# Pairwise bilinear field interactions feeding a small dense network

A Trainium2 kernel in raw Bass, and a series of changes to it. Each change is traced through the code, then its result is given.

Eight tiles of 128 rows are processed; GpSimd gathers 32 embeddings per row into one of two `emb` buffers, and TensorE transposes them and multiplies them by pair kernels, 32 blocks per tile. Blocks and transposes share three PSUM slots `u_ps`: TensorE raises `slot_filled` for each fill, and VectorE raises `slot_emptied` once it has multiplied or copied the slot out. Sixteen straight blocks per tile put their products in the ring `prod_s`, where ScalarE and VectorE sum them along the free dimension. Sixteen turned blocks use the ring `prod_t`, and TensorE sums them into `side_ps` through `pick_sb`, counted by `picked`. Except for the last tile, whose network runs at the end, the sums and the dense columns pass through the network one tile later, with its phases woven between the next tile's blocks and ordered by `side_copied`, `mlp_part` and `logit_mm`.

## The inputs

The reference program's inputs, by name, type and shape:

~~~text
dense_ctx: float32 [1024, 16]
ids: int32 [1024, 32]
tbl_0: float32 [12500, 64]
tbl_1: float32 [125000, 64]
tbl_2: float32 [1000, 64]
tbl_3: float32 [12500, 64]
tbl_4: float32 [12500, 64]
tbl_5: float32 [125000, 64]
tbl_6: float32 [12500, 64]
tbl_7: float32 [125000, 64]
tbl_8: float32 [1000, 64]
tbl_9: float32 [1000, 64]
tbl_10: float32 [1000, 64]
tbl_11: float32 [1000, 64]
tbl_12: float32 [1250, 64]
tbl_13: float32 [1000, 64]
tbl_14: float32 [1250, 64]
tbl_15: float32 [12500, 64]
tbl_16: float32 [1250, 64]
tbl_17: float32 [1000, 64]
tbl_18: float32 [12500, 64]
tbl_19: float32 [1250, 64]
tbl_20: float32 [12500, 64]
tbl_21: float32 [12500, 64]
tbl_22: float32 [1250, 64]
tbl_23: float32 [1000, 64]
tbl_24: float32 [1250, 64]
tbl_25: float32 [1250, 64]
tbl_26: float32 [1000, 64]
tbl_27: float32 [1000, 64]
tbl_28: float32 [1000, 64]
tbl_29: float32 [1000, 64]
tbl_30: float32 [1000, 64]
tbl_31: float32 [1000, 64]
W_top1: float32 [512, 512]
b_top1: float32 [512]
W_top2: float32 [512, 256]
b_top2: float32 [256]
W_top3: float32 [256, 1]
L0_rec_kernel: float32 [64, 496, 64]
~~~

## The kernel

This version passes the check below.

~~~python
from contextlib import ExitStack
from dataclasses import dataclass
import numpy as np
import concourse.bass as bass
from concourse import mybir
F32 = mybir.dt.float32
I32 = mybir.dt.int32
ALU = mybir.AluOpType
ACT = mybir.ActivationFunctionType
AX_X = mybir.AxisListType.X
P = 128
FIELDS = 32
EMBED = 64
BATCH = 1024
DENSE = 16
HID1, HID2 = 512, 256
TILES = BATCH // P
PAIRS = FIELDS * (FIELDS - 1) // 2
HALVES = 2
SLOTS = 8
BANK = SLOTS * EMBED
GROUPS = 4
GROUP = FIELDS // GROUPS
GROUP_PAIRS = GROUP // 2
@dataclass(frozen=True)
class Work:
    lower: tuple
    upper: tuple
    products: tuple
    slots: int = SLOTS
    def pieces(self):
        both = [(0, *p) for p in self.lower], [(1, *p) for p in self.upper]
        return [p for k in range(2) for side in both for p in side[k:k + 1]]
def full(m, c):
    return Work(((m, 0, SLOTS),), ((m, 0, SLOTS),), ((0, SLOTS, SLOTS * c, SLOTS * c),))
def own_first(g):
    m, f = GROUP_PAIRS * g, GROUP * g
    return Work(((m + 1, 0, 3), (m + 2, 3, 4)), ((m + 1, 0, 2), (m + 2, 2, 5)),
                ((0, 2, f, f), (2, 1, f + 3, f + 4), (3, 4, f, f)), 7)
def own_last(g):
    m, f = GROUP_PAIRS * g, GROUP * g
    return Work(((m, 0, 1), (m + 3, 1, 6)), ((m + 3, 0, 7),), ((0, 1, f + 1, f + 6), (1, 6, f, f)), 7)
def plan_blocks():
    def fulls(m):
        return [full(m, c) for c in range(m // GROUP_PAIRS)]
    blocks = [
        own_first(0), own_last(0), *fulls(4), *fulls(5), *fulls(6), own_first(1), *fulls(7), own_last(1),
        *fulls(8), *fulls(9), *fulls(10), own_first(2), *fulls(11), own_last(2),
        *fulls(12), *fulls(13), *fulls(14), own_first(3), *fulls(15)[:2], own_last(3), *fulls(15)[2:]]
    order = "SSTTTSSSTSTTTSST" "TSTTSTSSSTTSSTST"
    plan = list(zip(blocks, [kind == "T" for kind in order], strict=True))
    assert all(len(b.products) == 1 for b, turned in plan if turned)
    return plan
PLAN = plan_blocks()
BLOCKS = [b for b, _ in PLAN]
TURNED = [t for _, t in PLAN]
NB = len(BLOCKS)
NT = sum(TURNED)
NS = NB - NT
K_AT = [EMBED * sum(b.slots for b in BLOCKS[:n]) for n in range(NB + 1)]
T_INDEX = [sum(TURNED[:n]) for n in range(NB)]
S_INDEX = [n - T_INDEX[n] for n in range(NB)]
STRAIGHT_AT = [n for n in range(NB) if not TURNED[n]]
TURNED_AT = [n for n in range(NB) if TURNED[n]]
FIRST_PARTS = [(0, 4), (4, 6), (6, 8), (8, 10), (10, 12), (12, 14), (14, 16)]
SECOND_PARTS = [(0, 4), (4, 8), (8, 12), (12, 16)]
PARTS = [(0, 8), (8, 12), (12, 16)]
def parts_of(t):
    return (FIRST_PARTS, SECOND_PARTS)[t] if t < 2 else PARTS
def part_of(parts, n):
    return next(p for p, (_, stop) in enumerate(parts) if max(piece[0] for piece in BLOCKS[n].lower) < stop)
LOW = SLOTS // 2
ON_DVE = 4
USLOTS = 3
SRING = 8
H0S = 3
YS = 2
TRING = 13
EMBS = 2
FIRST_GATHERS = {10: ("turn", 0), 12: ("u", 0), 14: ("u", 1), 16: ("turn", 1), 18: ("u", 2), 20: ("u", 3),
                 21: ("turn", 2), 22: ("u", 4), 23: ("u", 5), 24: ("u", 6), 25: ("turn", 3), 26: ("u", 7),
                 27: ("u", 8), 28: ("u", 9), 29: ("turn", 4), 30: ("u", 10), 31: ("u", 11)}
SECOND_GATHERS = [
    ("u", 12), ("u", 13), ("u", 14), ("u", 15), ("turn", 5), ("u", 16), ("u", 17), ("u", 18), ("u", 19), ("u", 20),
    ("turn", 6), ("u", 21), ("u", 22), ("u", 24), ("u", 25), ("pick", 1), ("u", 26), ("u", 27), ("pick", 5),
    ("u", 28), ("u", 29), ("u", 30), ("u", 31)]
THIRD_FROM = 9
def places(n):
    b = BLOCKS[n]
    found = []
    for half, side in enumerate((b.lower, b.upper)):
        with_k = {at + d: 2 * m + half for m, at, w in side for d in range(w)}
        other = {p[0] + d: p[2 + half] + d for p in b.products for d in range(p[1])}
        found += [(half * SLOTS + s, with_k[s], other[s]) for s in range(b.slots)]
    return found
def act_slots(n):
    return [s for s, _, _ in places(n)][:HALVES * BLOCKS[n].slots - ON_DVE]
ACT_COLUMN = [sum(len(act_slots(k)) for k in range(n) if not TURNED[k]) for n in range(NB)]
ON_ACT = sum(len(act_slots(n)) for n in range(NB) if not TURNED[n])
STRAIGHT = ON_ACT + NS * ON_DVE
S_CHUNKS = (STRAIGHT + DENSE) // P
T_CHUNKS = NT * HALVES * SLOTS // P
DIRECT_FROM = 3
PHASES_AT = {7: 0, 9: 1, 10: 2, 12: 3, 17: 4, 19: 5}
RELU_AT = {0: (10, 0), 1: (17, 0)}
PHASES = len(PHASES_AT)
DIRECT_TO = RELU_AT[1][0] + (RELU_AT[1][1] > 0)
FIRST_DIRECT = ACT_COLUMN[DIRECT_FROM]
STOP_DIRECT = ACT_COLUMN[DIRECT_TO]
LAST_STRAIGHT = max(n for n in range(NB) if not TURNED[n])
LAST_ON_ACT = BLOCKS[LAST_STRAIGHT].slots
LAST_SHARED = ACT_COLUMN[LAST_STRAIGHT] + LAST_ON_ACT
CHUNKS = S_CHUNKS + T_CHUNKS
QUAD = 32
PICK = T_CHUNKS * P
assert (STRAIGHT + DENSE) % P == 0 and (NT * HALVES * SLOTS) % P == 0 and CHUNKS == 4
def sum_place(b, half, d):
    return d % T_CHUNKS, QUAD * (half * HALVES + d // T_CHUNKS), b
def pair_row(i, j):
    i, j = min(i, j), max(i, j)
    return i * (2 * FIELDS - i - 1) // 2 + j - i - 1
def w1_rows():
    rows = [None] * (T_CHUNKS * P)
    for n in range(NB):
        if TURNED[n]:
            for s, j, i in places(n):
                chunk, quad, place = sum_place(T_INDEX[n], s // SLOTS, s % SLOTS // 2)
                rows[chunk * P + quad + 2 * place + s % 2] = pair_row(i, j)
    straight = [n for n in range(NB) if not TURNED[n]]
    rows += [pair_row(i, j) for n in straight for s, i, j in places(n) if s in act_slots(n)]
    rows += [pair_row(i, j) for n in straight for s, i, j in places(n) if s not in act_slots(n)]
    return rows + list(range(PAIRS, PAIRS + DENSE))
K_PER_LOAD = 2
K_WITH_PART = [4, 6, 8, 10, 12, 14, 16]
FIRST_TURN_AT = {0: 0, 2: 1, 4: 2, 7: 3, 10: 4, 16: 5, 21: 6}
EARLY_TURN_AT = 27
FIRST_EARLY_TURN_AT = 28
SECOND_TURN_AT = {0: 1, 5: 2, 12: 3}
TURN_AT = {4: 1, 12: 2}
def own_turns(t):
    return SECOND_TURN_AT if t == 1 else TURN_AT
def early_turn(t, n):
    return t + 1 < TILES and n == (EARLY_TURN_AT if t else FIRST_EARLY_TURN_AT)
def slot_uses():
    uses = []
    for t in range(TILES):
        for n in range(NB):
            if t == 0 and n in FIRST_TURN_AT:
                uses.append(("turn", 0, FIRST_TURN_AT[n]))
            uses.append(("u", t, n))
            if t > 0 and n in own_turns(t):
                uses.append(("turn", t, own_turns(t)[n]))
            if early_turn(t, n):
                uses.append(("turn", t + 1, 0))
    return uses
SLOT_USE = {use: at for at, use in enumerate(slot_uses())}
def used(t, n):
    return SLOT_USE["u", t, n] + 1
def turned(t, n):
    return SLOT_USE["turn", t, part_of(parts_of(t), n)] + 1
assert all(turned(t, n) < used(t, n) for t in range(TILES) for n in range(NB))
PORTION = NT // 4
LATE_SPREAD_AT, SUMS_AT, LATE_SUMS_AT, SPREAD_AT = 4, 23, 27, 31
SPREAD_COPY_AT, LOGIT_COPY_AT = (4, 9), (21, 6)
LAST_SPREAD_AT = 29
PICKS_AT = [SUMS_AT, LATE_SUMS_AT, SPREAD_AT, LATE_SPREAD_AT]
STEPS = 3
LOGIT = CHUNKS - 1
def build(nc, ids, tables, k_pairs, dense, w1, b1, w2, b2, w3, ident, pick, out):
    with ExitStack() as ctx:
        def sb(name, shape, dt=F32):
            return ctx.enter_context(nc.sbuf_tensor(name, shape, dt))
        def sem(name):
            return ctx.enter_context(nc.semaphore(name))
        k_sb = sb("k_sb", [P, K_AT[NB]])
        emb = [sb(f"emb{u}", [P, FIELDS * EMBED]) for u in range(EMBS)]
        emb_t = [sb(f"emb_t{u}", [P, FIELDS // 2, P]) for u in range(2)]
        prod_s = sb("prod_s", [P, SRING * HALVES * BANK])
        prod_t = [sb(f"prod_t{s}", [P, HALVES * BANK]) for s in range(TRING)]
        h0 = [sb(f"h0_{t}", [P, STRAIGHT + DENSE]) for t in range(H0S)]
        h0_t = sb("h0_t", [P, CHUNKS, P])
        h1_t = sb("h1_t", [P, 4, P])
        h2_t = sb("h2_t", [P, 2, P])
        y_row = sb("y_row", [1, YS * P])
        w1_sb = sb("w1_sb", [P, 4, HID1])
        w2_sb = sb("w2_sb", [P, 4, HID2])
        w3_sb = sb("w3_sb", [P, 2])
        b1_sb = sb("b1_sb", [P, 4])
        b2_sb = sb("b2_sb", [P, 2])
        id_sb = sb("id_sb", [P, P])
        pick_sb = sb("pick_sb", [P, 62])
        ids_sb = sb("ids_sb", [P, TILES, FIELDS], I32)
        pause = sb("pause", [P, (TILES - 1) * FIELDS])
        u_ps = [ctx.enter_context(nc.psum_tensor(f"u_ps{s}", [P, HALVES * BANK], F32)) for s in range(USLOTS)]
        side_ps = ctx.enter_context(nc.psum_tensor("side_ps", [P, 4, P], F32))
        acc_ps = ctx.enter_context(nc.psum_tensor("acc_ps", [P, 4, P], F32))
        mlp_ps = [side_ps[:, :2], acc_ps[:, 2:]]
        first_ids_loaded = sem("first_ids_loaded")
        ids_loaded = sem("ids_loaded")
        id_loaded = sem("id_loaded")
        pick_loaded = sem("pick_loaded")
        weights_loaded = sem("weights_loaded")
        dense_loaded = [sem(f"dense_loaded{b}") for b in range(H0S)]
        first_gathered = [sem(f"first_gathered{p}") for p in range(len(FIRST_PARTS))]
        second_gathered = [sem(f"second_gathered{p}") for p in range(len(SECOND_PARTS))]
        gathered = [[sem(f"gathered{b}_{p}") for p in range(len(PARTS))] for b in range(EMBS)]
        k_loaded = [sem(f"k_loaded{c}") for c in range(K_WITH_PART[-1])]
        slot_filled = sem("slot_filled")
        slot_emptied = sem("slot_emptied")
        summed_v = sem("summed_v")
        summed_a = sem("summed_a")
        acc_copied = sem("acc_copied")
        picked = sem("picked")
        side_spread = sem("side_spread")
        mlp_part = sem("mlp_part")
        acc_emptied = sem("acc_emptied")
        logit_mm = sem("logit_mm")
        side_copied = sem("side_copied")
        last_turned = sem("last_turned")
        last_copied = sem("last_copied")
        last_h1_mm = sem("last_h1_mm")
        last_h1_a = sem("last_h1_a")
        last_h1_v = sem("last_h1_v")
        last_h2_mm = sem("last_h2_mm")
        last_h2_a = sem("last_h2_a")
        last_h2_v = sem("last_h2_v")
        y_copied = sem("y_copied")
        stored = [sem(f"stored{b}") for b in range(YS)]
        last = TILES - 1
        h1_ps = [u_ps[SLOT_USE["u", last, n] % USLOTS][:, half * BANK:half * BANK + P]
                 for n in (NB - 3, NB - 2) for half in range(2)]
        h2_ps = [u_ps[SLOT_USE["u", last, NB - 1] % USLOTS][:, half * BANK:half * BANK + P] for half in range(2)]
        spread_ps = acc_ps[:, 4 - S_CHUNKS:]
        acc = acc_ps[:].rearrange("p c b -> p (c b)")
        def buffer(t, n):
            at = (t * NS + S_INDEX[n]) % SRING
            return prod_s[:, at * HALVES * BANK:(at + 1) * HALVES * BANK]
        block = ctx.enter_context(nc.Block())
        @block.gpsimd
        def _(pool):
            pool.wait_ge(first_ids_loaded, 16)
            for t in range(TILES):
                if t == 1:
                    pool.wait_ge(ids_loaded, 16)
                for f in range(FIELDS):
                    part = next(p for p, (_, stop) in enumerate(parts_of(t)) if f < 2 * stop)
                    arrived = (first_gathered, second_gathered)[t][part] if t < 2 else gathered[t % EMBS][part]
                    if t == 0 and f in FIRST_GATHERS or t == 1 and f < len(SECOND_GATHERS):
                        kind, at = SECOND_GATHERS[f] if t else FIRST_GATHERS[f]
                        if kind == "pick":
                            pool.wait_ge(picked, at + 1)
                        else:
                            pool.wait_ge(slot_emptied, SLOT_USE[kind, 0, at] + 1)
                    elif t > 1 and f == 0:
                        pool.wait_ge(slot_emptied, used(t - 1, THIRD_FROM))
                    if t > 0:
                        nc.gpsimd.memset(pause[:, (t - 1) * FIELDS + f:(t - 1) * FIELDS + f + 1], 0.0)
                    nc.gpsimd.indirect_dma_start(
                        emb[t % EMBS][:, f * EMBED:(f + 1) * EMBED], None, tables[f],
                        bass.IndirectOffsetOnAxis(ap=ids_sb[:, t, f:f + 1], axis=0),
                    ).then_inc(arrived, 16)
        @block.sync
        def _(sp):
            by_tile = ids.rearrange("(t p) f -> p t f", p=P)
            sp.dma_start(ids_sb[:, 0], by_tile[:, 0]).then_inc(first_ids_loaded, 16)
            sp.dma_start(id_sb[:], ident).then_inc(id_loaded, 16)
            sp.dma_start(ids_sb[:, 1:], by_tile[:, 1:]).then_inc(ids_loaded, 16)
            c = 0
            for p, stop in enumerate(K_WITH_PART):
                while c < stop:
                    if c == 1 or (c > 1 and c == K_WITH_PART[p - 1]):
                        first, last = FIRST_PARTS[p]
                        sp.wait_ge(first_gathered[p], 16 * 2 * (last - first))
                    cols = slice(K_AT[c * K_PER_LOAD], K_AT[min((c + 1) * K_PER_LOAD, NB)])
                    sp.dma_start(k_sb[:, cols], k_pairs[:, cols]).then_inc(k_loaded[c], 16)
                    c += 1
            sp.dma_start(pick_sb[:], pick).then_inc(pick_loaded, 16)
            def load_dense(t):
                sp.dma_start(h0[t % H0S][:, STRAIGHT:], dense[bass.ts(t, P), :]).then_inc(dense_loaded[t % H0S], 16)
            for t in range(H0S):
                load_dense(t)
            sp.dma_start(w1_sb[:], w1.rearrange("(c p) n -> p c n", p=P)).then_inc(weights_loaded, 16)
            sp.dma_start(w2_sb[:], w2.rearrange("(c p) n -> p c n", p=P)).then_inc(weights_loaded, 16)
            sp.dma_start(w3_sb[:], w3).then_inc(weights_loaded, 16)
            sp.dma_start(b1_sb[:], b1).then_inc(weights_loaded, 16)
            sp.dma_start(b2_sb[:], b2).then_inc(weights_loaded, 16)
            for t in range(TILES):
                sp.wait_ge(y_copied, t + 1)
                sp.dma_start(out[:, bass.ts(t, P)], y_row[:, bass.ts(t % YS, P)]).then_inc(stored[t % YS], 16)
                if t + H0S < TILES:
                    load_dense(t + H0S)
            for b in range(YS):
                sp.wait_ge(stored[b], 16 * (TILES // YS))
        @block.scalar
        def _(act):
            def sum_block(t, n, first, stop):
                act.wait_ge(slot_emptied, used(t, n))
                product = buffer(t, n)
                here = act_slots(n)[:LAST_ON_ACT] if (t, n) == (last, LAST_STRAIGHT) else act_slots(n)
                for at in range(first, min(stop, len(here))):
                    slot = product[:, here[at] * EMBED:(here[at] + 1) * EMBED]
                    column = ACT_COLUMN[n] + at
                    to = h0[t % H0S] if DIRECT_FROM <= n < DIRECT_TO else acc
                    done = nc.scalar.activation(slot, slot, ACT.Copy, accum_out=to[:, column:column + 1])
                    if at == len(here) - 1:
                        done.then_inc(summed_a, 1)
            def empty_acc(t):
                act.wait_ge(summed_a, t * NS + S_INDEX[DIRECT_FROM])
                nc.scalar.activation(h0[t % H0S][:, :FIRST_DIRECT], acc[:, :FIRST_DIRECT], ACT.Copy).then_inc(acc_emptied, 1)
            def copy_acc(t):
                act.wait_ge(summed_a, (t + 1) * NS)
                stop = ON_ACT if t < last else LAST_SHARED
                nc.scalar.activation(h0[t % H0S][:, STOP_DIRECT:stop], acc[:, STOP_DIRECT:stop], ACT.Copy).then_inc(acc_copied, 1)
            def copy_spread(t):
                act.wait_ge(side_spread, t + 1)
                nc.scalar.activation(h0_t[:], side_ps[:], ACT.Copy).then_inc(side_copied, 1)
            def hidden1(t):
                act.wait_ge(mlp_part, PHASES * t + 4)
                for m in range(4):
                    done = nc.scalar.activation(h1_t[:, m], mlp_ps[m // 2][:, m % 2], ACT.Relu, bias=b1_sb[:, m:m + 1])
                done.then_inc(side_copied, 1)
            def hidden2(t):
                act.wait_ge(mlp_part, PHASES * t + 6)
                for m in range(2):
                    done = nc.scalar.activation(h2_t[:, m], mlp_ps[m][:, 0], ACT.Relu, bias=b2_sb[:, m:m + 1])
                done.then_inc(side_copied, 1)
            def copy_logit(t):
                act.wait_ge(logit_mm, t + 1)
                if t + 1 < TILES:
                    act.wait_ge(picked, (t + 1) * NT + PORTION)
                if t >= YS:
                    act.wait_ge(stored[t % YS], 16 * (t // YS))
                nc.scalar.activation(y_row[:, bass.ts(t % YS, P)], side_ps[0:1, LOGIT], ACT.Copy).then_inc(y_copied, 1)
            for t in range(TILES):
                if t == 1:
                    act.wait_ge(weights_loaded, 80)
                for n in range(NB):
                    if n == DIRECT_FROM:
                        empty_acc(t)
                    begun = 0
                    for step, (at, sums) in ((copy_logit, LOGIT_COPY_AT), (copy_spread, SPREAD_COPY_AT),
                                             (hidden1, RELU_AT[0]), (hidden2, RELU_AT[1])):
                        if t > 0 and at == n:
                            if not TURNED[n] and sums > begun:
                                sum_block(t, n, begun, sums)
                                begun = sums
                            step(t - 1)
                    if not TURNED[n]:
                        sum_block(t, n, begun, HALVES * SLOTS)
                    if t > 0 and n == 0:
                        copy_acc(t - 1)
            copy_acc(last)
            act.wait_ge(picked, TILES * NT)
            nc.scalar.activation(h0_t[:, :T_CHUNKS], side_ps[:, :T_CHUNKS], ACT.Copy).then_inc(last_copied, 1)
            act.wait_ge(last_turned, 1)
            nc.scalar.activation(h0_t[:, T_CHUNKS:], spread_ps, ACT.Copy).then_inc(last_copied, 1)
            for m in (0, 2):
                act.wait_ge(last_h1_mm, m + 1)
                nc.scalar.activation(h1_t[:, m], h1_ps[m], ACT.Relu, bias=b1_sb[:, m:m + 1]).then_inc(last_h1_a, 1)
            act.wait_ge(last_h2_mm, 1)
            nc.scalar.activation(h2_t[:, 0], h2_ps[0], ACT.Relu, bias=b2_sb[:, 0:1]).then_inc(last_h2_a, 1)
            copy_logit(last)
        @block.vector
        def _(dve):
            def copy_turned(t, part):
                at = SLOT_USE["turn", t, part]
                dve.wait_ge(slot_filled, at + 1)
                first, last = parts_of(t)[part]
                turned_half = u_ps[at % USLOTS][:].rearrange("p (h m b) -> p m h b", h=HALVES, b=P // 2)
                nc.vector.tensor_copy(emb_t[t % 2][:, first:last, :].rearrange("p m (h b) -> p m h b", h=HALVES),
                                      turned_half[:, :last - first]).then_inc(slot_emptied, 1)
            def multiply(t, n):
                at = SLOT_USE["u", t, n]
                dve.wait_ge(slot_filled, at + 1)
                u = u_ps[at % USLOTS][:].rearrange("p (h x) -> p h x", h=HALVES)
                if TURNED[n]:
                    at = t * NT + T_INDEX[n]
                    (_, _, i0, _), = BLOCKS[n].products
                    low = emb_t[t % 2][:, i0 // 2:i0 // 2 + LOW, :].rearrange("p k b -> p (k b)")
                    done = nc.vector.tensor_tensor(
                        prod_t[at % TRING][:].rearrange("p (h x) -> p h x", h=HALVES), u,
                        low.unsqueeze(1).to_broadcast([P, HALVES, BANK]), ALU.mult)
                else:
                    at = t * NS + S_INDEX[n]
                    if at >= SRING:
                        dve.wait_ge(summed_a, at - SRING + 1)
                    product = buffer(t, n).rearrange("p (h x) -> p h x", h=HALVES)
                    by_field = emb[t % EMBS][:].rearrange("p (f e) -> p f e", e=EMBED)
                    for s, w, lower, upper in BLOCKS[n].products:
                        cols = slice(s * EMBED, (s + w) * EMBED)
                        if lower == upper:
                            low = emb[t % EMBS][:, lower * EMBED:(lower + w) * EMBED]
                            low = low.unsqueeze(1).to_broadcast([P, HALVES, w * EMBED])
                        else:
                            low = by_field[:, lower:upper + 1:upper - lower]
                        done = nc.vector.tensor_tensor(product[:, :, cols], u[:, :, cols], low, ALU.mult)
                done.then_inc(slot_emptied, 1)
            def sum_two(t, k):
                first, second = STRAIGHT_AT[k], STRAIGHT_AT[k + 1]
                dve.wait_ge(slot_emptied, used(t, second))
                if (t, second) == (last, LAST_STRAIGHT):
                    upper = buffer(t, second)[:, BANK:BANK + (ON_ACT - LAST_SHARED) * EMBED]
                    nc.vector.tensor_reduce(h0[t % H0S][:, LAST_SHARED:ON_ACT],
                                            upper.rearrange("p (n e) -> p n e", e=EMBED), AX_X, ALU.add)
                step = HALVES * BANK + (BLOCKS[second].slots - BLOCKS[first].slots) * EMBED
                start = (t * NS + k) % SRING * HALVES * BANK + (SLOTS + BLOCKS[first].slots - ON_DVE) * EMBED
                column = ON_ACT + k * ON_DVE
                nc.vector.tensor_reduce(h0[t % H0S][:, column:column + 2 * ON_DVE].rearrange("p (k n) -> p k n", k=2),
                                        two_runs(start, step), AX_X, ALU.add).then_inc(summed_v, 1)
            def two_runs(start, step):
                both = prod_s[:, start:start + 2 * step] if start + 2 * step <= SRING * HALVES * BANK else None
                if both is None:
                    both = prod_s[:, start + ON_DVE * EMBED - step:start + ON_DVE * EMBED + step]
                    return both.rearrange("p (k x) -> p k x", k=2)[:, :, step - ON_DVE * EMBED:].rearrange(
                        "p k (n e) -> p k n e", e=EMBED)
                return both.rearrange("p (k x) -> p k x", k=2)[:, :, :ON_DVE * EMBED].rearrange(
                    "p k (n e) -> p k n e", e=EMBED)
            for t in range(TILES):
                for n in range(NB):
                    if t == 0 and n in FIRST_TURN_AT:
                        copy_turned(0, FIRST_TURN_AT[n])
                    multiply(t, n)
                    if t > 0 and n in own_turns(t):
                        copy_turned(t, own_turns(t)[n])
                    if early_turn(t, n):
                        copy_turned(t + 1, 0)
                    if n > 0 and not TURNED[n - 1] and S_INDEX[n - 1] % 2 == 1:
                        sum_two(t, S_INDEX[n - 1] - 1)
                if not TURNED[NB - 1]:
                    sum_two(t, NS - 2)
            dve.wait_ge(weights_loaded, 80)
            for m in (1, 3):
                dve.wait_ge(last_h1_mm, m + 1)
                nc.vector.tensor_scalar(h1_t[:, m], h1_ps[m], b1_sb[:, m:m + 1], 0.0, ALU.add, ALU.max,
                                        ).then_inc(last_h1_v, 1)
            dve.wait_ge(last_h2_mm, 2)
            nc.vector.tensor_scalar(h2_t[:, 1], h2_ps[1], b2_sb[:, 1:2], 0.0, ALU.add, ALU.max).then_inc(last_h2_v, 1)
        @block.tensor
        def _(pe):
            def slot_free(at):
                if at >= USLOTS:
                    pe.wait_ge(slot_emptied, at - USLOTS + 1)
                return u_ps[at % USLOTS]
            def turn_part(t, part):
                first, stop = parts_of(t)[part]
                if t < 2:
                    pe.wait_ge((first_gathered, second_gathered)[t][part], 16 * 2 * (stop - first))
                else:
                    pe.wait_ge(gathered[t % EMBS][part], 16 * 2 * (stop - first) * (t // EMBS))
                u = slot_free(SLOT_USE["turn", t, part])
                for m in range(first, stop):
                    for half in range(HALVES):
                        rows = slice(half * P // 2, (half + 1) * P // 2)
                        at = half * BANK + (m - first) * P // 2
                        done = nc.tensor.transpose(u[:, at:at + P // 2],
                                                   emb[t % EMBS][rows, 2 * m * EMBED:(2 * m + 2) * EMBED],
                                                   id_sb[rows, rows])
                done.then_inc(slot_filled, 1)
            def block_u(t, n):
                at = SLOT_USE["u", t, n]
                if turned(t, n) > at - USLOTS + 1:
                    pe.wait_ge(slot_emptied, turned(t, n))
                u = slot_free(at)
                if t == 0:
                    pe.wait_ge(k_loaded[n // K_PER_LOAD], 16)
                if TURNED[n]:
                    (m, _, _), = BLOCKS[n].lower
                    for d in range(LOW):
                        for half in range(HALVES):
                            rows = slice(half * EMBED, (half + 1) * EMBED)
                            done = nc.tensor.matmul(
                                u[:, half * BANK + d * P:half * BANK + (d + 1) * P],
                                k_sb[rows, K_AT[n] + d * P:K_AT[n] + (d + 1) * P],
                                emb_t[t % 2][rows, m], start=True, stop=True)
                else:
                    for half, m, s, w in BLOCKS[n].pieces():
                        rows = slice(half * EMBED, (half + 1) * EMBED)
                        done = nc.tensor.matmul(
                            u[:, half * BANK + s * EMBED:half * BANK + (s + w) * EMBED], emb_t[t % 2][rows, m],
                            k_sb[rows, K_AT[n] + s * EMBED:K_AT[n] + (s + w) * EMBED], start=True, stop=True)
                done.then_inc(slot_filled, 1)
            def pick_sums(t, first, stop):
                for b in range(first, stop):
                    at = t * NT + b
                    pe.wait_ge(slot_emptied, used(t, TURNED_AT[b]))
                    for half in range(HALVES):
                        for d in range(0, LOW, T_CHUNKS):
                            _, quad, place = sum_place(b, half, d)
                            cols = slice(half * BANK + d * P, half * BANK + d * P + PICK)
                            done = nc.tensor.matmul(
                                side_ps[quad:quad + QUAD, :T_CHUNKS].rearrange("p c b -> p (c b)"),
                                pick_sb[:, 30 - 2 * place:62 - 2 * place], prod_t[at % TRING][:, cols],
                                start=(b == 0), stop=(b == NT - 1))
                    done.then_inc(picked, 1)
            def sums(t):
                if t > 0:
                    logit(t - 1)
                pick_sums(t, 0, PORTION)
            def late_sums(t):
                if t > 0:
                    pe.wait_ge(y_copied, t)
                pick_sums(t, PORTION, 2 * PORTION)
            def late_spread(t):
                pick_sums(t, 3 * PORTION, NT)
                spread_straight(t, side_ps[:, T_CHUNKS:]).then_inc(side_spread, 1)
            def spread_straight(t, to):
                pe.wait_ge(dense_loaded[t % H0S], 16 * (t // H0S + 1))
                pe.wait_ge(summed_v, (t + 1) * NS // 2)
                pe.wait_ge(acc_copied, t + 1)
                for c in range(S_CHUNKS):
                    done = nc.tensor.transpose(to[:, c], h0[t % H0S][:, c * P:(c + 1) * P], id_sb[:])
                return done
            def layer(to, weights, x, swapped, m0, m1):
                for c in range(4):
                    for half, m in enumerate((m1, m0) if swapped else (m0, m1)):
                        rows = slice(half * P // 2, (half + 1) * P // 2)
                        done = nc.tensor.matmul(to[m], weights[rows, c, m * P:(m + 1) * P], x[rows, c],
                                                start=(not swapped and c == 0), stop=(swapped and c == 3))
                done.then_inc(mlp_part, 1)
            def hidden(t, phase):
                if phase == 0:
                    pe.wait_ge(side_copied, STEPS * t + 1)
                    pe.wait_ge(acc_emptied, t + 2)
                elif phase == 4:
                    pe.wait_ge(side_copied, STEPS * t + 2)
                else:
                    pe.wait_ge(mlp_part, PHASES * t + phase)
                pair, swapped = phase // 2, phase % 2 == 1
                if pair < 2:
                    layer([mlp_ps[m // 2][:, m % 2] for m in range(4)], w1_sb, h0_t, swapped, pair, pair + 2)
                else:
                    layer([mlp_ps[m][:, 0] for m in range(2)], w2_sb, h1_t, swapped, 0, 1)
            def logit(t):
                pe.wait_ge(side_copied, STEPS * t + 3)
                logit_sums().then_inc(logit_mm, 1)
            def logit_sums():
                for c in range(2):
                    done = nc.tensor.matmul(side_ps[0:1, LOGIT], w3_sb[:, c:c + 1], h2_t[:, c],
                                            start=(c == 0), stop=(c == 1))
                return done
            def last_hidden1(m, first, stop):
                for c in range(first, stop):
                    done = nc.tensor.matmul(h1_ps[m], w1_sb[:, c, m * P:(m + 1) * P], h0_t[:, c],
                                            start=(c == 0), stop=(c == CHUNKS - 1))
                return done
            def last_hidden2():
                pe.wait_ge(slot_emptied, used(last, NB - 1))
                for c in range(4):
                    if c % 2 == 0:
                        pe.wait_ge(last_h1_a, c // 2 + 1)
                    else:
                        pe.wait_ge(last_h1_v, c // 2 + 1)
                    for m in range(2):
                        done = nc.tensor.matmul(h2_ps[m], w2_sb[:, c, m * P:(m + 1) * P], h1_t[:, c],
                                                start=(c == 0), stop=(c == 3))
                        if c == 3:
                            done.then_inc(last_h2_mm, 1)
            pe.wait_ge(id_loaded, 16)
            for t in range(TILES):
                if t == 1:
                    pe.wait_ge(weights_loaded, 80)
                for n in range(NB):
                    if t == 0 and n in FIRST_TURN_AT:
                        turn_part(0, FIRST_TURN_AT[n])
                    block_u(t, n)
                    if t > 0:
                        if n == LATE_SPREAD_AT:
                            late_spread(t - 1)
                        if n in own_turns(t):
                            turn_part(t, own_turns(t)[n])
                        if n in PHASES_AT:
                            hidden(t - 1, PHASES_AT[n])
                    if n == SUMS_AT:
                        if t == 0:
                            pe.wait_ge(pick_loaded, 16)
                        sums(t)
                    if n == LATE_SUMS_AT:
                        late_sums(t)
                    if early_turn(t, n):
                        turn_part(t + 1, 0)
                    if n == (SPREAD_AT if t + 1 < TILES else LAST_SPREAD_AT):
                        pick_sums(t, 2 * PORTION, 3 * PORTION)
            pick_sums(last, 3 * PORTION, NT - 1)
            pick_sums(last, NT - 1, NT)
            spread_straight(last, spread_ps).then_inc(last_turned, 1)
            pe.wait_ge(slot_emptied, used(last, NB - 2))
            pe.wait_ge(last_copied, 1)
            for m in range(4):
                last_hidden1(m, 0, T_CHUNKS)
            pe.wait_ge(last_copied, 2)
            for m in range(4):
                last_hidden1(m, T_CHUNKS, CHUNKS).then_inc(last_h1_mm, 1)
            last_hidden2()
            pe.wait_ge(last_h2_a, 1)
            pe.wait_ge(last_h2_v, 1)
            logit_sums().then_inc(logit_mm, 1)
def by_partition(v):
    return np.ascontiguousarray(np.asarray(v).reshape(-1, P).T)
def k_by_block(k):
    blocks = np.empty((HALVES * EMBED, K_AT[NB]), k.dtype)
    for n in range(NB):
        for s, with_k, other in places(n):
            pair = k[:, pair_row(with_k, other)]
            half, at = s // SLOTS, K_AT[n] + s % SLOTS * EMBED
            blocks[half * EMBED:(half + 1) * EMBED, at:at + EMBED] = pair if with_k > other else pair.T
    return blocks
def kernel(**inputs):
    import concourse.bacc as bacc
    from concourse.bass_utils import run_bass_kernel_spmd
    pick = np.zeros((P, 62), np.float32)
    pick[:EMBED, 30] = 1
    pick[EMBED:, 31] = 1
    arrays = {
        "ids": np.asarray(inputs["ids"]),
        "k_pairs": np.ascontiguousarray(k_by_block(np.asarray(inputs["L0_rec_kernel"]))),
        "dense": np.asarray(inputs["dense_ctx"]),
        "w1": np.asarray(inputs["W_top1"])[w1_rows()],
        "b1": by_partition(inputs["b_top1"]),
        "w2": np.asarray(inputs["W_top2"]),
        "b2": by_partition(inputs["b_top2"]),
        "w3": by_partition(inputs["W_top3"]),
        "ident": np.eye(P, dtype=np.float32),
        "pick": pick,
    }
    for f in range(FIELDS):
        arrays[f"tbl_{f}"] = np.asarray(inputs[f"tbl_{f}"])
    nc = bacc.Bacc("TRN2", target_bir_lowering=False, num_devices=1)
    ap = {n: nc.dram_tensor(n, a.shape, mybir.dt.from_np(a.dtype), kind="ExternalInput").ap()
          for n, a in arrays.items()}
    out = nc.dram_tensor("out", (1, BATCH), F32, kind="ExternalOutput").ap()
    build(nc, ap["ids"], [ap[f"tbl_{f}"] for f in range(FIELDS)], ap["k_pairs"], ap["dense"],
          ap["w1"], ap["b1"], ap["w2"], ap["b2"], ap["w3"], ap["ident"], ap["pick"], out)
    r = run_bass_kernel_spmd(nc, [arrays], core_ids=[0])
    return r.results[0]["out"].reshape(BATCH, 1)
~~~

## The check

Each version is built for the chip and then run in the instruction-level simulator with its race detector on. The run must end, and the outputs must be finite and agree with the reference within bounds. A version can fail by a data race (a PSUM bank conflict among them), a semaphore race, a deadlock, NaN or inf, wrong values, a read of memory that it has not written, or a refusal by the build. The simulator fills memory that was never written with NaN and refuses most reads of bytes that still belong to an earlier tile.

## Change 1, to the kernel above

This one passes the check and is taken as given; a later change starts from it.

~~~diff
--- before.py
+++ after.py
@@ -235,6 +235,19 @@
         def buffer(t, n):
             at = (t * NS + S_INDEX[n]) % SRING
             return prod_s[:, at * HALVES * BANK:(at + 1) * HALVES * BANK]
+        def two_runs(start, step):
+            both = prod_s[:, start:start + 2 * step] if start + 2 * step <= SRING * HALVES * BANK else None
+            if both is None:
+                both = prod_s[:, start + ON_DVE * EMBED - step:start + ON_DVE * EMBED + step]
+                return both.rearrange("p (k x) -> p k x", k=2)[:, :, step - ON_DVE * EMBED:].rearrange(
+                    "p k (n e) -> p k n e", e=EMBED)
+            return both.rearrange("p (k x) -> p k x", k=2)[:, :, :ON_DVE * EMBED].rearrange(
+                "p k (n e) -> p k n e", e=EMBED)
+        def pair_products(t, k):
+            first, second = STRAIGHT_AT[k], STRAIGHT_AT[k + 1]
+            step = HALVES * BANK + (BLOCKS[second].slots - BLOCKS[first].slots) * EMBED
+            start = (t * NS + k) % SRING * HALVES * BANK + (SLOTS + BLOCKS[first].slots - ON_DVE) * EMBED
+            return two_runs(start, step)
         block = ctx.enter_context(nc.Block())
         @block.gpsimd
         def _(pool):
~~~

## Change 2, on top of change 1

~~~diff
--- before.py
+++ after.py
@@ -77,6 +77,12 @@
 YS = 2
 TRING = 13
 EMBS = 2
+GATHER_AT = [
+    ("u", 9), ("u", 10), ("u", 12), ("mlp", 2), ("u", 13), ("u", 14), ("u", 15), ("u", 17), ("u", 18), ("mlp", 4),
+    ("u", 19), ("u", 21), ("u", 22), ("pick", 0), ("pick", 3), ("u", 24), ("u", 26), ("pick", 4), ("pick", 7),
+    ("u", 28), ("u", 29), ("u", 31), ("pick", 10)]
+OWN_GATHER_AT = [
+    ("u", 0), ("u", 1), ("u", 3), ("pick", 15), ("u", 4), ("u", 5), ("u", 6), ("u", 8), ("mlp", 0)]
 FIRST_GATHERS = {10: ("turn", 0), 12: ("u", 0), 14: ("u", 1), 16: ("turn", 1), 18: ("u", 2), 20: ("u", 3),
                  21: ("turn", 2), 22: ("u", 4), 23: ("u", 5), 24: ("u", 6), 25: ("turn", 3), 26: ("u", 7),
                  27: ("u", 8), 28: ("u", 9), 29: ("turn", 4), 30: ("u", 10), 31: ("u", 11)}
@@ -84,7 +90,22 @@
     ("u", 12), ("u", 13), ("u", 14), ("u", 15), ("turn", 5), ("u", 16), ("u", 17), ("u", 18), ("u", 19), ("u", 20),
     ("turn", 6), ("u", 21), ("u", 22), ("u", 24), ("u", 25), ("pick", 1), ("u", 26), ("u", 27), ("pick", 5),
     ("u", 28), ("u", 29), ("u", 30), ("u", 31)]
-THIRD_FROM = 9
+assert len(GATHER_AT) + len(OWN_GATHER_AT) == FIELDS and len(SECOND_GATHERS) == len(GATHER_AT)
+HALVED_BEHIND = {10: 2, 18: 6, 24: 8, 28: 10}
+HALVED_SUM_AT = {2: 14, 6: 22, 8: 28, 10: 31}
+HALVED = sorted(HALVED_SUM_AT)
+def halved(t, k):
+    return t > 0 and k in HALVED
+def halved_before(t, k):
+    return max(t - 1, 0) * len(HALVED) + sum(j < k for j in HALVED if t > 0)
+def gather_behind(n):
+    early = [f for f, (kind, at) in enumerate(GATHER_AT) if kind == "u" and at == n]
+    own = [f + len(GATHER_AT) for f, (kind, at) in enumerate(OWN_GATHER_AT) if kind == "u" and at == n]
+    return 1 if early else 0, (early + own)[0]
+def gather_step(t, f):
+    early = f < len(GATHER_AT)
+    tile, step = (t - 1, GATHER_AT[f]) if early else (t, OWN_GATHER_AT[f - len(GATHER_AT)])
+    return tile, step
 def places(n):
     b = BLOCKS[n]
     found = []
@@ -190,7 +211,6 @@
         id_sb = sb("id_sb", [P, P])
         pick_sb = sb("pick_sb", [P, 62])
         ids_sb = sb("ids_sb", [P, TILES, FIELDS], I32)
-        pause = sb("pause", [P, (TILES - 1) * FIELDS])
         u_ps = [ctx.enter_context(nc.psum_tensor(f"u_ps{s}", [P, HALVES * BANK], F32)) for s in range(USLOTS)]
         side_ps = ctx.enter_context(nc.psum_tensor("side_ps", [P, 4, P], F32))
         acc_ps = ctx.enter_context(nc.psum_tensor("acc_ps", [P, 4, P], F32))
@@ -208,6 +228,7 @@
         slot_filled = sem("slot_filled")
         slot_emptied = sem("slot_emptied")
         summed_v = sem("summed_v")
+        halves_added = sem("halves_added")
         summed_a = sem("summed_a")
         acc_copied = sem("acc_copied")
         picked = sem("picked")
@@ -251,6 +272,11 @@
         block = ctx.enter_context(nc.Block())
         @block.gpsimd
         def _(pool):
+            def add_halves(t, k):
+                pool.wait_ge(slot_emptied, used(t, STRAIGHT_AT[k + 1]))
+                products = pair_products(t, k)
+                low, high = products[:, :, :, :EMBED // 2], products[:, :, :, EMBED // 2:]
+                nc.gpsimd.tensor_tensor(low, low, high, ALU.add).then_inc(halves_added, 1)
             pool.wait_ge(first_ids_loaded, 16)
             for t in range(TILES):
                 if t == 1:
@@ -264,14 +290,26 @@
                             pool.wait_ge(picked, at + 1)
                         else:
                             pool.wait_ge(slot_emptied, SLOT_USE[kind, 0, at] + 1)
-                    elif t > 1 and f == 0:
-                        pool.wait_ge(slot_emptied, used(t - 1, THIRD_FROM))
-                    if t > 0:
-                        nc.gpsimd.memset(pause[:, (t - 1) * FIELDS + f:(t - 1) * FIELDS + f + 1], 0.0)
+                    elif t > 0:
+                        tile, (kind, at) = gather_step(t, f)
+                        if kind == "u":
+                            pool.wait_ge(slot_filled, used(tile, at))
+                        elif kind == "pick":
+                            of = tile - 1 if at >= 3 * PORTION else tile
+                            pool.wait_ge(picked, of * NT + at + 1)
+                        else:
+                            pool.wait_ge(mlp_part, (tile - 1) * PHASES + at + 1)
                     nc.gpsimd.indirect_dma_start(
                         emb[t % EMBS][:, f * EMBED:(f + 1) * EMBED], None, tables[f],
                         bass.IndirectOffsetOnAxis(ap=ids_sb[:, t, f:f + 1], axis=0),
                     ).then_inc(arrived, 16)
+                    for n, k in HALVED_BEHIND.items():
+                        ahead, gather = gather_behind(n)
+                        if f == gather and t - ahead > 0:
+                            add_halves(t - ahead, k)
+            for n, k in HALVED_BEHIND.items():
+                if gather_behind(n)[0]:
+                    add_halves(last, k)
         @block.sync
         def _(sp):
             by_tile = ids.rearrange("(t p) f -> p t f", p=P)
~~~

The change paces the gathers by a table of waits, drops `pause`, and has GpSimd add the halves of some products in place in `prod_s`. Two things are to be checked: whether every gather into `emb` starts after that buffer's last reader, and whether `sum_two` is ordered against `add_halves` on the same columns and counts each product once.

At `t == 1` the buffer `emb[1]` has no earlier reader. At `t == 2` gather 0 waits for `slot_filled` at `used(1, 9)`, and that block is slot 51. TensorE fills slot 51 after `slot_free` has seen `slot_emptied` at 49, and tile 0 ends with slot 39. VectorE empties slots in order, so every reader of `emb[0]` is done; later tiles have one slot less of margin.

`add_halves(1, 2)` follows gather 1 of `t == 2`. It waits for `used(1, 6)`, behind a wait for `slot_filled` at `used(1, 10)`. That fill, slot 52, needed `slot_emptied` at 50, the count that `multiply(1, 7)` brings.

VectorE issues `sum_two(1, 2)` directly behind `multiply(1, 7)`. It too waits only for `used(1, 6)`, and it raises `summed_v`, which GpSimd does not await. The reduce reads all 64 columns of each slot while GpSimd may overwrite the first 32, so write and read are unordered.

In the opposite order the upper half would count twice. That second fault shows only in finished outputs; the unordered write is met while the kernel runs.

Verdict: it fails with a data race.

Result: the version failed with a data race.

~~~text
RaceCondition: Single-core race (core 0)
WRITE(prod_s) without proper synchronization with prior op READ(prod_s) which is DVE instruction #78, but this WRITE is only synchronized with DVE instructions through #77.
Prior Instruction I-3008 : DVE TensorReduce wait:S[slot_emptied]>=49 out=[dt.float32@h0_1_set+184:[[256, 128], [1, 8]]] in=[dt.float32@prod_s_set+2752:[[8192, 128], [1088, 2], [64, 4], [1, 64]]] op=AluOpType.add axis=AxisListType.X  update:S[summed_v]++1
Current Instruction I-304 :  PL TensorTensor wait:S[slot_emptied]>=49 out=[dt.float32@prod_s_set+2752:[[8192, 128], [1088, 2], [64, 4], [1, 32]]] in=[dt.float32@prod_s_set+2752:[[8192, 128], [1088, 2], [64, 4], [1, 32]], dt.float32@prod_s_set+2784:[[8192, 128], [1088, 2], [64, 4], [1, 32]]] op=AluOpType.add  update:S[halves_added]++1
~~~

## Change 3, to the kernel above

~~~diff
--- before.py
+++ after.py
@@ -77,6 +77,12 @@
 YS = 2
 TRING = 13
 EMBS = 2
+GATHER_AT = [
+    ("u", 9), ("u", 10), ("u", 12), ("mlp", 2), ("u", 13), ("u", 14), ("u", 15), ("u", 17), ("u", 18), ("mlp", 4),
+    ("u", 19), ("u", 21), ("u", 22), ("pick", 0), ("pick", 3), ("u", 24), ("u", 26), ("pick", 4), ("pick", 7),
+    ("u", 28), ("u", 29), ("u", 31), ("pick", 10)]
+OWN_GATHER_AT = [
+    ("u", 0), ("u", 1), ("u", 3), ("pick", 15), ("u", 4), ("u", 5), ("u", 6), ("u", 8), ("mlp", 0)]
 FIRST_GATHERS = {10: ("turn", 0), 12: ("u", 0), 14: ("u", 1), 16: ("turn", 1), 18: ("u", 2), 20: ("u", 3),
                  21: ("turn", 2), 22: ("u", 4), 23: ("u", 5), 24: ("u", 6), 25: ("turn", 3), 26: ("u", 7),
                  27: ("u", 8), 28: ("u", 9), 29: ("turn", 4), 30: ("u", 10), 31: ("u", 11)}
@@ -84,7 +90,11 @@
     ("u", 12), ("u", 13), ("u", 14), ("u", 15), ("turn", 5), ("u", 16), ("u", 17), ("u", 18), ("u", 19), ("u", 20),
     ("turn", 6), ("u", 21), ("u", 22), ("u", 24), ("u", 25), ("pick", 1), ("u", 26), ("u", 27), ("pick", 5),
     ("u", 28), ("u", 29), ("u", 30), ("u", 31)]
-THIRD_FROM = 9
+assert len(GATHER_AT) + len(OWN_GATHER_AT) == FIELDS and len(SECOND_GATHERS) == len(GATHER_AT)
+def gather_step(t, f):
+    early = f < len(GATHER_AT)
+    tile, step = (t - 1, GATHER_AT[f]) if early else (t, OWN_GATHER_AT[f - len(GATHER_AT)])
+    return tile, step
 def places(n):
     b = BLOCKS[n]
     found = []
@@ -190,7 +200,6 @@
         id_sb = sb("id_sb", [P, P])
         pick_sb = sb("pick_sb", [P, 62])
         ids_sb = sb("ids_sb", [P, TILES, FIELDS], I32)
-        pause = sb("pause", [P, (TILES - 1) * FIELDS])
         u_ps = [ctx.enter_context(nc.psum_tensor(f"u_ps{s}", [P, HALVES * BANK], F32)) for s in range(USLOTS)]
         side_ps = ctx.enter_context(nc.psum_tensor("side_ps", [P, 4, P], F32))
         acc_ps = ctx.enter_context(nc.psum_tensor("acc_ps", [P, 4, P], F32))
@@ -251,10 +260,15 @@
                             pool.wait_ge(picked, at + 1)
                         else:
                             pool.wait_ge(slot_emptied, SLOT_USE[kind, 0, at] + 1)
-                    elif t > 1 and f == 0:
-                        pool.wait_ge(slot_emptied, used(t - 1, THIRD_FROM))
-                    if t > 0:
-                        nc.gpsimd.memset(pause[:, (t - 1) * FIELDS + f:(t - 1) * FIELDS + f + 1], 0.0)
+                    elif t > 0:
+                        tile, (kind, at) = gather_step(t, f)
+                        if kind == "u":
+                            pool.wait_ge(slot_filled, used(tile, at))
+                        elif kind == "pick":
+                            of = tile - 1 if at >= 3 * PORTION else tile
+                            pool.wait_ge(picked, of * NT + at + 1)
+                        else:
+                            pool.wait_ge(mlp_part, (tile - 1) * PHASES + at + 1)
                     nc.gpsimd.indirect_dma_start(
                         emb[t % EMBS][:, f * EMBED:(f + 1) * EMBED], None, tables[f],
                         bass.IndirectOffsetOnAxis(ap=ids_sb[:, t, f:f + 1], axis=0),
~~~

The change removes `pause` and its memsets and gives the later gathers their own waits on `slot_filled`, `picked` or `mlp_part`. Two things are to be checked: whether these waits place each write of `emb[t % EMBS]` after the last read of tile t - 2, and whether each awaited count is reached without TensorE first needing that gather in `turn_part`.

At `t == 1` the buffer `emb[1]` has no earlier reader. At `t == 2` gather 0 takes `("u", 9)` and waits for `slot_filled` at 52, the fill of slot 51. `slot_free` let that fill start once `slot_emptied` was 49, and tile 0 ends with slot 39. VectorE empties slots in order, so tile 0's transposes and multiplies are done. From `t == 3` block 9 lies ten slots into its tile, which again covers tile t - 2. Later gathers queue behind this wait.

For `t > 1` fields 0 to 15 are needed by `turn_part(t, 0)` after block 27 of tile t - 1, and their waits reach no further than `("u", 24)`. Fields 16 to 23 are needed after block 4 of tile t; their last waits are `("pick", 10)`, raised after block 31, and `("u", 0)`. Fields 24 to 31 are needed after block 12, with waits ending at `("u", 8)` and `("mlp", 0)`, whose phase follows block 7.

At `t == 1` field 23 waits on block 0 and is needed after block 5. Every awaited count precedes the turn that needs it.

Verdict: it passes the check.

Result: the version passed the check.

## Change 4, to the kernel above

~~~diff
--- before.py
+++ after.py
@@ -190,7 +190,7 @@
         id_sb = sb("id_sb", [P, P])
         pick_sb = sb("pick_sb", [P, 62])
         ids_sb = sb("ids_sb", [P, TILES, FIELDS], I32)
-        pause = sb("pause", [P, (TILES - 1) * FIELDS])
+        pause = sb("pause", [P, 8])
         u_ps = [ctx.enter_context(nc.psum_tensor(f"u_ps{s}", [P, HALVES * BANK], F32)) for s in range(USLOTS)]
         side_ps = ctx.enter_context(nc.psum_tensor("side_ps", [P, 4, P], F32))
         acc_ps = ctx.enter_context(nc.psum_tensor("acc_ps", [P, 4, P], F32))
@@ -254,7 +254,7 @@
                     elif t > 1 and f == 0:
                         pool.wait_ge(slot_emptied, used(t - 1, THIRD_FROM))
                     if t > 0:
-                        nc.gpsimd.memset(pause[:, (t - 1) * FIELDS + f:(t - 1) * FIELDS + f + 1], 0.0)
+                        nc.gpsimd.memset(pause[:], 0.0)
                     nc.gpsimd.indirect_dma_start(
                         emb[t % EMBS][:, f * EMBED:(f + 1) * EMBED], None, tables[f],
                         bass.IndirectOffsetOnAxis(ap=ids_sb[:, t, f:f + 1], axis=0),
~~~

The change shrinks `pause` to eight columns and has the memset before each later gather write all of it instead of one column of its own. Two things are to be checked: whether successive GpSimd memsets of the same bytes of `pause` are ordered as the race detector requires, and whether the gathers into `emb` still start after that buffer's last readers.

At `t == 1` the first entries of `SECOND_GATHERS` are `("u", 12)` and `("u", 13)`, slots 17 and 18. GpSimd waits for `slot_emptied` at 18, issues `nc.gpsimd.memset(pause[:], 0.0)` and a gather, then waits for 19 and issues the same memset. VectorE's `multiply` brings both counts, and neither memset carries `then_inc`. Count 19 does not depend on that first gather either, because `turn_part(1, 0)` first reads it after block 28.

The Trainium skill, "GPSIMD Engine Reference", says that a Pool instruction's completion holds back what waits on its semaphore, not the next Pool instruction. The two writes of the same eight columns are therefore unordered, which is a race. A chip would not be harmed, since both write zeros and nothing reads `pause`.

The gathers keep their order. `emb[1]` is fresh at `t == 1`, and at `t == 2` gather 0 waits for `used(1, THIRD_FROM)`, count 52, past all 40 slots of tile 0. The fault is in the memsets alone.

Verdict: it fails with a data race.

Result: the version failed with a data race.

~~~text
RaceCondition: Single-core race (core 0)
WRITE(pause) without proper synchronization with prior op WRITE(pause) which is Pool instruction #37, but this WRITE is only synchronized with Pool instructions through #4.
Prior Instruction I-168 :  PL Memset wait:S[slot_emptied]>=18 out=[dt.float32@pause_set:[[8, 128], [1, 8]]] mode=Const constant=0 
Current Instruction I-173 :  PL Memset wait:S[slot_emptied]>=19 out=[dt.float32@pause_set:[[8, 128], [1, 8]]] mode=Const constant=0 
~~~

## Change 5, to the kernel above

~~~diff
--- before.py
+++ after.py
@@ -254,7 +254,7 @@
                     elif t > 1 and f == 0:
                         pool.wait_ge(slot_emptied, used(t - 1, THIRD_FROM))
                     if t > 0:
-                        nc.gpsimd.memset(pause[:, (t - 1) * FIELDS + f:(t - 1) * FIELDS + f + 1], 0.0)
+                        nc.gpsimd.memset(pause[:], 0.0)
                     nc.gpsimd.indirect_dma_start(
                         emb[t % EMBS][:, f * EMBED:(f + 1) * EMBED], None, tables[f],
                         bass.IndirectOffsetOnAxis(ap=ids_sb[:, t, f:f + 1], axis=0),
~~~

The change keeps `pause` at its full size and has the memset before each later gather write the whole buffer instead of one column. Two things are to be checked: whether the gathers into `emb` remain ordered after the reads of the tile two before, and whether each memset of `pause` is ordered after the previous one that wrote the same bytes.

At `t == 1` the gathers write `emb[1]`, which has no earlier reader. At `t == 2` gather 0 stands behind `pool.wait_ge(slot_emptied, used(t - 1, THIRD_FROM))`. Block 9 of tile 1 is slot 51, so the count is 52, and tile 0 used slots 0 to 39. VectorE empties slots in order, so the transposes and multiplies that read `emb[0]` have finished. The remaining gathers of the tile queue behind that wait, so this place holds.

`pause` has 7 × 32 = 224 columns. The line it starts from writes column `(t - 1) * FIELDS + f`, so each column is written once. Now all 224 memsets write all 224 columns. At `t == 1` the first waits for slot 17 to be emptied and the second for slot 18; both counts are raised by VectorE's `multiply`. A memset carries no `then_inc`, so the second one's wait says nothing about the first one's completion.

Two writes of the same bytes are thus unordered, and the race rule is broken at the second memset. Only the simulator's rule suffers: every write is 0.0 and `pause` is never read.

Verdict: it fails with a data race.

Result: the version failed with a data race.

~~~text
RaceCondition: Single-core race (core 0)
WRITE(pause) without proper synchronization with prior op WRITE(pause) which is Pool instruction #37, but this WRITE is only synchronized with Pool instructions through #4.
Prior Instruction I-168 :  PL Memset wait:S[slot_emptied]>=18 out=[dt.float32@pause_set:[[224, 128], [1, 224]]] mode=Const constant=0 
Current Instruction I-173 :  PL Memset wait:S[slot_emptied]>=19 out=[dt.float32@pause_set:[[224, 128], [1, 224]]] mode=Const constant=0 
~~~

## Change 6, on top of change 3

~~~diff
--- before.py
+++ after.py
@@ -79,16 +79,16 @@
 EMBS = 2
 GATHER_AT = [
     ("u", 9), ("u", 10), ("u", 12), ("mlp", 2), ("u", 13), ("u", 14), ("u", 15), ("u", 17), ("u", 18), ("mlp", 4),
-    ("u", 19), ("u", 21), ("u", 22), ("pick", 0), ("pick", 3), ("u", 24), ("u", 26), ("pick", 4), ("pick", 7),
-    ("u", 28), ("u", 29), ("u", 31), ("pick", 10)]
+    ("u", 19), ("u", 21), ("u", 22), ("done", 21), ("done", 22), ("u", 24), ("u", 26), ("done", 25), ("done", 26),
+    ("u", 28), ("u", 29), ("u", 31), ("done", 30)]
 OWN_GATHER_AT = [
-    ("u", 0), ("u", 1), ("u", 3), ("pick", 15), ("u", 4), ("u", 5), ("u", 6), ("u", 8), ("mlp", 0)]
+    ("u", 0), ("u", 1), ("u", 3), ("done", 2), ("u", 4), ("u", 5), ("u", 6), ("u", 8), ("mlp", 0)]
 FIRST_GATHERS = {10: ("turn", 0), 12: ("u", 0), 14: ("u", 1), 16: ("turn", 1), 18: ("u", 2), 20: ("u", 3),
                  21: ("turn", 2), 22: ("u", 4), 23: ("u", 5), 24: ("u", 6), 25: ("turn", 3), 26: ("u", 7),
                  27: ("u", 8), 28: ("u", 9), 29: ("turn", 4), 30: ("u", 10), 31: ("u", 11)}
 SECOND_GATHERS = [
     ("u", 12), ("u", 13), ("u", 14), ("u", 15), ("turn", 5), ("u", 16), ("u", 17), ("u", 18), ("u", 19), ("u", 20),
-    ("turn", 6), ("u", 21), ("u", 22), ("u", 24), ("u", 25), ("pick", 1), ("u", 26), ("u", 27), ("pick", 5),
+    ("turn", 6), ("u", 21), ("u", 22), ("u", 23), ("u", 24), ("u", 25), ("u", 26), ("u", 27), ("turn", 0),
     ("u", 28), ("u", 29), ("u", 30), ("u", 31)]
 assert len(GATHER_AT) + len(OWN_GATHER_AT) == FIELDS and len(SECOND_GATHERS) == len(GATHER_AT)
 def gather_step(t, f):
@@ -169,7 +169,8 @@
 def turned(t, n):
     return SLOT_USE["turn", t, part_of(parts_of(t), n)] + 1
 assert all(turned(t, n) < used(t, n) for t in range(TILES) for n in range(NB))
-PORTION = NT // 4
+PORTIONS = 4
+PORTION = NT // PORTIONS
 LATE_SPREAD_AT, SUMS_AT, LATE_SUMS_AT, SPREAD_AT = 4, 23, 27, 31
 SPREAD_COPY_AT, LOGIT_COPY_AT = (4, 9), (21, 6)
 LAST_SPREAD_AT = 29
@@ -200,6 +201,7 @@
         id_sb = sb("id_sb", [P, P])
         pick_sb = sb("pick_sb", [P, 62])
         ids_sb = sb("ids_sb", [P, TILES, FIELDS], I32)
+        pause = sb("pause", [P, (TILES - 1) * FIELDS])
         u_ps = [ctx.enter_context(nc.psum_tensor(f"u_ps{s}", [P, HALVES * BANK], F32)) for s in range(USLOTS)]
         side_ps = ctx.enter_context(nc.psum_tensor("side_ps", [P, 4, P], F32))
         acc_ps = ctx.enter_context(nc.psum_tensor("acc_ps", [P, 4, P], F32))
@@ -256,17 +258,13 @@
                     arrived = (first_gathered, second_gathered)[t][part] if t < 2 else gathered[t % EMBS][part]
                     if t == 0 and f in FIRST_GATHERS or t == 1 and f < len(SECOND_GATHERS):
                         kind, at = SECOND_GATHERS[f] if t else FIRST_GATHERS[f]
-                        if kind == "pick":
-                            pool.wait_ge(picked, at + 1)
-                        else:
-                            pool.wait_ge(slot_emptied, SLOT_USE[kind, 0, at] + 1)
+                        pool.wait_ge(slot_emptied, SLOT_USE[kind, 0, at] + 1)
                     elif t > 0:
                         tile, (kind, at) = gather_step(t, f)
                         if kind == "u":
                             pool.wait_ge(slot_filled, used(tile, at))
-                        elif kind == "pick":
-                            of = tile - 1 if at >= 3 * PORTION else tile
-                            pool.wait_ge(picked, of * NT + at + 1)
+                        elif kind == "done":
+                            pool.wait_ge(slot_emptied, used(tile, at))
                         else:
                             pool.wait_ge(mlp_part, (tile - 1) * PHASES + at + 1)
                     nc.gpsimd.indirect_dma_start(
@@ -341,7 +339,7 @@
             def copy_logit(t):
                 act.wait_ge(logit_mm, t + 1)
                 if t + 1 < TILES:
-                    act.wait_ge(picked, (t + 1) * NT + PORTION)
+                    act.wait_ge(picked, (t + 1) * PORTIONS + 1)
                 if t >= YS:
                     act.wait_ge(stored[t % YS], 16 * (t // YS))
                 nc.scalar.activation(y_row[:, bass.ts(t % YS, P)], side_ps[0:1, LOGIT], ACT.Copy).then_inc(y_copied, 1)
@@ -364,7 +362,7 @@
                     if t > 0 and n == 0:
                         copy_acc(t - 1)
             copy_acc(last)
-            act.wait_ge(picked, TILES * NT)
+            act.wait_ge(picked, TILES * PORTIONS)
             nc.scalar.activation(h0_t[:, :T_CHUNKS], side_ps[:, :T_CHUNKS], ACT.Copy).then_inc(last_copied, 1)
             act.wait_ge(last_turned, 1)
             nc.scalar.activation(h0_t[:, T_CHUNKS:], spread_ps, ACT.Copy).then_inc(last_copied, 1)
@@ -505,7 +503,7 @@
                                 side_ps[quad:quad + QUAD, :T_CHUNKS].rearrange("p c b -> p (c b)"),
                                 pick_sb[:, 30 - 2 * place:62 - 2 * place], prod_t[at % TRING][:, cols],
                                 start=(b == 0), stop=(b == NT - 1))
-                    done.then_inc(picked, 1)
+                done.then_inc(picked, 1)
             def sums(t):
                 if t > 0:
                     logit(t - 1)
@@ -594,8 +592,7 @@
                         turn_part(t + 1, 0)
                     if n == (SPREAD_AT if t + 1 < TILES else LAST_SPREAD_AT):
                         pick_sums(t, 2 * PORTION, 3 * PORTION)
-            pick_sums(last, 3 * PORTION, NT - 1)
-            pick_sums(last, NT - 1, NT)
+            pick_sums(last, 3 * PORTION, NT)
             spread_straight(last, spread_ps).then_inc(last_turned, 1)
             pe.wait_ge(slot_emptied, used(last, NB - 2))
             pe.wait_ge(last_copied, 1)
~~~

The change increments `picked` once per `pick_sums` call, restates its waits in `PORTIONS`, moves the gathers' `picked` waits to `slot_emptied`, and allocates `pause` without using it. Two things are to be checked: whether each tile makes exactly `PORTIONS` calls, so that both ScalarE waits on `picked` cover the intended matmuls, and whether every `slot_emptied` count a gather awaits is reached before `turn_part` needs that gather.

`done.then_inc(picked, 1)` now stands after the loop over `b`, on the call's last matmul. With `NT` 16 and `PORTION` 4, tile t makes four calls: in `sums`, in `late_sums`, after block 31 (29 in the last tile), and in `late_spread` one tile later or at the end. Count `(t + 1) * PORTIONS + 1` is thus the call in `sums(t + 1)`, right behind `logit(t)`. `late_sums(t + 1)` awaits `y_copied` before writing `side_ps` again, so `copy_logit` reads alone. Count 32 is the last tile's last call, and the Trainium skill, "TensorE: Matmul & The Clock Gate", says matmuls complete in program order.

For `t > 1` fields 0 to 15 are needed after block 27 of tile t - 1, and their `done` waits name blocks 21 and 22. Fields 16 to 23, needed after block 4 of tile t, name 25, 26 and 30 of tile t - 1. Fields 24 to 31, needed after block 12, name block 2. In `SECOND_GATHERS` all counts belong to tile 0, and `("turn", 0)` awaits only 1. Each count is reached first.

Verdict: it passes the check.

Result: the version passed the check.

## Change 7, on top of change 6

~~~diff
--- before.py
+++ after.py
@@ -201,7 +201,6 @@
         id_sb = sb("id_sb", [P, P])
         pick_sb = sb("pick_sb", [P, 62])
         ids_sb = sb("ids_sb", [P, TILES, FIELDS], I32)
-        pause = sb("pause", [P, (TILES - 1) * FIELDS])
         u_ps = [ctx.enter_context(nc.psum_tensor(f"u_ps{s}", [P, HALVES * BANK], F32)) for s in range(USLOTS)]
         side_ps = ctx.enter_context(nc.psum_tensor("side_ps", [P, 4, P], F32))
         acc_ps = ctx.enter_context(nc.psum_tensor("acc_ps", [P, 4, P], F32))
@@ -592,7 +591,8 @@
                         turn_part(t + 1, 0)
                     if n == (SPREAD_AT if t + 1 < TILES else LAST_SPREAD_AT):
                         pick_sums(t, 2 * PORTION, 3 * PORTION)
-            pick_sums(last, 3 * PORTION, NT)
+            pick_sums(last, 3 * PORTION, NT - 1)
+            pick_sums(last, NT - 1, NT)
             spread_straight(last, spread_ps).then_inc(last_turned, 1)
             pe.wait_ge(slot_emptied, used(last, NB - 2))
             pe.wait_ge(last_copied, 1)
~~~

The change removes the unused `pause` buffer and splits the last tile's final `pick_sums` call into two calls. Two things are to be checked: whether no remaining instruction names `pause`, and whether `picked` reaches `TILES * PORTIONS` only once the last matmul into `side_ps[:, :T_CHUNKS]` has completed, before ScalarE copies it to `h0_t`.

In the version it starts from, `pause` occurs only in its `sb` allocation; the gathers wait and issue without a memset. Deleting that line therefore leaves no instruction without its operand, and this place holds.

`pick_sums` raises `picked` once per call, after its loop over `b`. Tiles 0 to 6 make four calls each, 28 in all. The last tile adds `sums`, `late_sums` and the call after block 29, which gives 31. Now `pick_sums(last, 3 * PORTION, NT - 1)` is call 32 and `pick_sums(last, NT - 1, NT)` is call 33.

ScalarE waits with `act.wait_ge(picked, TILES * PORTIONS)`, which is 32. That count arrives with the last matmul for `b` = 14, while the four matmuls for `b` = 15 are still to write `side_ps[:, :T_CHUNKS]`. They also wait for `used(last, 31)`, so ScalarE can be ahead. Its copy reads partitions 0 to 127 of the same 2048-byte bank that TensorE then writes, starting with the quadrant of partitions 0 to 31. Nothing orders the two, so the bank conflicts, and the sums of `b` = 15 could be missing from `h0_t`.

Verdict: it fails with a data race.

Result: the version failed with a data race.

~~~text
PsumBankConflict: PSUM bank conflict (core 0): Activation READ(side_ps) and the earlier PE WRITE(side_ps) both use PSUM bank 6, partitions 0-31, and nothing orders them: the earlier instruction is PE instruction #2505 and engine Activation is only synchronized with PE instructions through #2504. Two engines may not access one 2048-byte PSUM bank within the same 32-partition quadrant at the same time, reads included and whether or not their bytes overlap (here partitions 0-31 on PE and 0-127 on Activation): the bank is one single-ported RAM per partition and the hardware does not arbitrate. On trn2 the NEFF runs to completion and NRT reports TRAINIUM_NC_ERROR_TYPE_PSUM_COLLISION (NRT_EXEC_COMPLETED_WITH_ERR, code 1004), a colliding read can return corrupted data and a colliding Activation or DVE write is mostly dropped; measured for every pairing of a PE write, an Activation read or write and a DVE read or write in one block, clean across quadrants and across banks. Order the two with a semaphore wait, or put them on different banks. (neuron-cc's scheduler fences such pairs, in a pass concourse does not run; Tile serializes the accesses to each PSUM bank.)
[cut]
~~~

## Change 8, on top of change 6

~~~diff
--- before.py
+++ after.py
@@ -201,7 +201,6 @@
         id_sb = sb("id_sb", [P, P])
         pick_sb = sb("pick_sb", [P, 62])
         ids_sb = sb("ids_sb", [P, TILES, FIELDS], I32)
-        pause = sb("pause", [P, (TILES - 1) * FIELDS])
         u_ps = [ctx.enter_context(nc.psum_tensor(f"u_ps{s}", [P, HALVES * BANK], F32)) for s in range(USLOTS)]
         side_ps = ctx.enter_context(nc.psum_tensor("side_ps", [P, 4, P], F32))
         acc_ps = ctx.enter_context(nc.psum_tensor("acc_ps", [P, 4, P], F32))
@@ -503,7 +502,7 @@
                                 side_ps[quad:quad + QUAD, :T_CHUNKS].rearrange("p c b -> p (c b)"),
                                 pick_sb[:, 30 - 2 * place:62 - 2 * place], prod_t[at % TRING][:, cols],
                                 start=(b == 0), stop=(b == NT - 1))
-                done.then_inc(picked, 1)
+                    done.then_inc(picked, 1)
             def sums(t):
                 if t > 0:
                     logit(t - 1)
~~~

The change removes the unused `pause` buffer and moves the increment of `picked` inside the loop of `pick_sums`, giving one per turned block. Two things are to be checked: whether `copy_logit`'s wait for `(t + 1) * PORTIONS + 1` still means that the next tile's first portion is done, and whether `picked` at `TILES * PORTIONS` means that all sums in `side_ps` are complete.

In the version it starts from, only its allocation names `pause`, so removing it changes no instruction. `done.then_inc(picked, 1)` now fires for every `b`, 16 times per tile, while the waits still count `PORTIONS` = 4 per tile. `copy_logit(0)` asks for `(0 + 1) * 4 + 1` = 5, and `picked` reaches 5 in `late_sums(0)`, back in tile 0.

ScalarE runs `copy_logit(0)` at block 21 of tile 1, so only `logit_mm` still holds it. TensorE raises that in `sums(1)` and goes straight on to `pick_sums(1, 0, 4)`, whose matmuls write partitions 0 to 31 among others. ScalarE meanwhile reads `side_ps[0:1, LOGIT]`. `side_ps` is 4 × 128 fp32, one 2048-byte bank, and the Trainium skill, "PSUM — Partial Sum Buffer", makes any two engines in one bank and quadrant at the same time a collision. The read is ordered behind the logit only, so it conflicts with the four blocks that follow.

`TILES * PORTIONS` = 32 is reached when tile 1's sums end, so the final copy of `side_ps` is unguarded too. It comes after tile 7; the logit copy in tile 1 is met first.

Verdict: it fails with a data race.

Result: the version failed with a data race.

~~~text
PsumBankConflict: PSUM bank conflict (core 0): Activation READ(side_ps) and the earlier PE WRITE(side_ps) both use PSUM bank 6, partitions 0-31, and nothing orders them: the earlier instruction is PE instruction #494 and engine Activation is only synchronized with PE instructions through #481. Two engines may not access one 2048-byte PSUM bank within the same 32-partition quadrant at the same time, reads included and whether or not their bytes overlap (here partitions 0-31 on PE and 0-0 on Activation): the bank is one single-ported RAM per partition and the hardware does not arbitrate. On trn2 the NEFF runs to completion and NRT reports TRAINIUM_NC_ERROR_TYPE_PSUM_COLLISION (NRT_EXEC_COMPLETED_WITH_ERR, code 1004), a colliding read can return corrupted data and a colliding Activation or DVE write is mostly dropped; measured for every pairing of a PE write, an Activation read or write and a DVE read or write in one block, clean across quadrants and across banks. Order the two with a semaphore wait, or put them on different banks. (neuron-cc's scheduler fences such pairs, in a pass concourse does not run; Tile serializes the accesses to each PSUM bank.)
[cut]
~~~
